# A change to a kernel

A Trainium2 kernel in raw Bass. Each change is traced through the code before it is run; then its result is given, and at the end why.

## The inputs

From the reference program:

~~~python
kernel_name = 'mk_decoder_postln_d1_seqx_r8_a140e9'
~~~

The reference program's inputs, by name, type and shape:

~~~text
x: float32 [32, 100, 128]
ctx_1024: float32 [32, 1444, 128]
L0_attn_W_r: float32 [128, 128]
L0_attn_b_r: float32 [128]
L0_attn_W_k: float32 [128, 128]
L0_attn_b_k: float32 [128]
L0_attn_W_v: float32 [128, 128]
L0_attn_b_v: float32 [128]
L0_attn_W_g: float32 [128, 128]
L0_attn_b_g: float32 [128]
L0_attn_W_o: float32 [128, 128]
L0_attn_b_o: float32 [128]
L0_attn_decay: float32 [16, 1, 1]
L0_attn_eta: float32 [16, 1, 1]
L0_attn_time_mix_r: float32 [1, 1, 128]
L0_attn_time_mix_k: float32 [1, 1, 128]
L0_attn_time_mix_v: float32 [1, 1, 128]
L0_attn_time_mix_g: float32 [1, 1, 128]
L0_attn_gn_weight: float32 [128]
L0_attn_gn_bias: float32 [128]
L0_xattn_Wq: float32 [128, 128]
L0_xattn_bq: float32 [128]
L0_xattn_Wk: float32 [128, 128]
L0_xattn_bk: float32 [128]
L0_xattn_Wv: float32 [128, 128]
L0_xattn_bv: float32 [128]
L0_xattn_Wo: float32 [128, 128]
L0_xattn_bo: float32 [128]
L0_ffn_gate_w: float32 [8, 128]
L0_ffn_gate_b: float32 [8]
L0_ffn_w1: float32 [8, 128, 128]
L0_ffn_b1: float32 [8, 128]
L0_ffn_w2: float32 [8, 128, 128]
L0_ffn_b2: float32 [8, 128]
L0_ffn_w3: float32 [8, 128, 128]
L0_ffn_b3: float32 [8, 128]
~~~

## The kernel

This version passes the check below. Parts that the changes do not touch are left out, as marked.

~~~python
from contextlib import ExitStack
import concourse.bass as bass
from concourse import mybir
F32 = mybir.dt.float32
BF16 = mybir.dt.bfloat16
I32 = mybir.dt.int32
U32 = mybir.dt.uint32
ALU = mybir.AluOpType
ACT = mybir.ActivationFunctionType
AX = mybir.AxisListType
RMAX = bass.bass_isa.ReduceOp.max
B, T, C = 32, 100, 128
H, D = 16, 8
S = 1444
E, TOPK = 8, 2
G = 4
NG = B // G
GT = G * T
# ... lines 19 to 28 left out
UC = 4 * 2 * T
KC = (482, 482, 480)
NU = KT * UNITS
SS = 3
# ... lines 33 to 40 stand in the diff
    return LAST if t == KT - 1 else 128
def build(nc, xT, xn, ctxT, Wrkvg, brkvg, mix, WoT, vec_c, bias_t, dec_in, eta_in,
          Wq, Wk, Wv, Wxo, gate_wT, gate_b, dec_all_in, headsel_in, w1, w2, w3, b12, b3, ident_in, iota_in, out):
    with ExitStack() as ctx:
        def sb(name, shape, dt=F32):
            return ctx.enter_context(nc.sbuf_tensor(name, shape, dt))
        def sem(name):
            return ctx.enter_context(nc.semaphore(name))
# ... lines 49 to 52 left out
        ident = sb("ident", [128, 128])
        iota = sb("iota", [128, E])
# ... lines 55 to 69 left out
        gw_s = sb("gw_s", [C, E])
        gb_s = sb("gb_s", [T, E])
        eps_s = sb("eps_s", [128, 1])
        x1 = sb("x1", [T, B + 1, C])
# ... lines 74 to 78 left out
        kabs = sb("kabs", [C, 4])
# ... lines 80 to 82 left out
        def view(off, n, shape=None, dt=F32, rows=128, **dims):
            v = arena[0:rows, off:off + n]
            if dt != F32:
                v = v.bitcast(dt)
            return v
        at = [0]
        def carve(n):
            o = at[0]
            at[0] += n
            assert at[0] <= 39000, at[0]
            return o
# ... lines 94 to 110 left out
        xin = [view(carve(G * C), G * C, rows=T).rearrange("p (b n) -> p b n", b=G) for _ in range(2)]
        attT = view(carve(GT), GT)
        osum = view(carve(G * C), G * C, rows=T).rearrange("p (b n) -> p b n", b=G)
        x1T = view(carve(GT), GT)
        qres = view(carve(GT), GT)
        qpart = view(carve(3 * GT // 2), 3 * GT // 2, dt=BF16).rearrange("p (s n) -> p s n", s=3)
        bst = view(carve(64), 64)
        at[0] = 0
        ctx_s = [view(carve(S), S) for _ in range(2)]
        kres = view(carve(KC[0]), KC[0])
        kpart = view(carve(3 * S // 2), 3 * S // 2, dt=BF16).rearrange("p (s n) -> p s n", s=3)
        kst = [view(carve(PAIRS * S // 2), PAIRS * S // 2, dt=BF16, rows=ROWS).rearrange("p (h n) -> p h n", h=PAIRS)
               for _ in range(2)]
        qst = [view(carve(PAIRS * T), PAIRS * T, dt=BF16, rows=ROWS).rearrange(
            "p (h e t) -> p h e t", h=PAIRS, e=2) for _ in range(2)]
        vst = [view(carve(KT * 256), KT * 256).rearrange("p (k h n) -> p k h n", k=KT, h=PAIRS) for _ in range(2)]
        pexp = [view(carve(UC), UC) for _ in range(SS)]
        dif = [view(carve(UC), UC) for _ in range(2)]
# ... lines 129 to 131 left out
        rden = view(carve(H), H, rows=T)
        attn = view(carve(C), C, rows=T).rearrange("p (h d) -> p h d", h=H)
        attnT = view(carve(T), T)
# ... lines 135 to 155 stand in the diff
        mixed_w = sem("mixed_w")
        xg_zero = sem("xg_zero")
        xg_in = [sem(f"xg_in{i}") for i in range(2)]
# ... lines 159 to 162 left out
        rkv_out = sem("rkv_out")
# ... lines 164 to 184 left out
        q_out = sem("q_out")
        ctx_in = [sem(f"ctx_in{i}") for i in range(2)]
        kpart_ready = sem("kpart_ready")
# ... lines 188 to 198 left out
        pv_done = sem("pv_done")
        stage2_set = sem("stage2_set")
        acc_copied = sem("acc_copied")
# ... lines 202 to 214 stand in the diff
        var3 = sem("var3")
        std3 = sem("std3")
        block = ctx.enter_context(nc.Block())
        NCONST = 19
        def passed(eng):
            eng.sem_inc(waits_passed, 1)
        def chained(eng, sm, base):
            n = [0]
            def link(ins):
                n[0] += 1
                ins.then_inc(sm, 1)
                eng.wait_ge(sm, base + n[0])
            return link, n
        N_STEP = 13
        @block.sync
        def _(sp):
            for dst, src in ((ident, ident_in), (iota, iota_in), (wrkvg, Wrkvg), (b_rkvg, brkvg), (mix_s, mix),
                             (wo_s, WoT), (vecc, vec_c), (bias_s, bias_t), (dec, dec_in),
                             (eta, eta_in), (wq_s, Wq), (wk_s, Wk), (wv_s, Wv), (wxo_s, Wxo), (gw_s, gate_wT),
                             (gb_s, gate_b), (dec_all, dec_all_in), (headsel, headsel_in)):
                sp.dma_start(dst[:], src).then_inc(consts_in, 16)
            sp.wait_ge(xg_zero, 1)
            with sp.Fori(0, NG // 2) as gg:
                for u in range(2):
# ... lines 239 to 241 left out
                    sp.dma_start(xg[u][:, :, 1:T + 1], xT[:, bass.ds(g * G, G), :]).then_inc(xg_in[u], 16)
                    sp.wait_ge(gated, g + 2)
                    passed(sp)
                    sp.dma_start(rkv_d[bass.ds(g * G, G)].rearrange("b t n -> t b n"),
                                 nat[u][:, :, 0:3 * C]).then_inc(rkv_out, 16)
            sp.wait_ge(rkv_out, 16 * NG + 16)
# ... lines 248 to 255 left out
            with sp.Fori(0, NG // 2) as gg:
                for u in range(2):
# ... lines 258 to 266 left out
                    sp.dma_start(qparts_d[:, :, bass.ds(g * GT, GT)].rearrange("s c n -> c s n"),
                                 qpart[:, :, :]).then_inc(q_out, 16)
                    sp.wait_ge(q_out, 16 * (g + 1) + 16)
# ... lines 270 to 273 left out
            def move_parts(b, src, u):
                o = 0
                for i, w in enumerate(KC):
                    sp.wait_ge(kpart_ready, b * 3 + i + 1)
# ... lines 278 to 287 left out
                passed(sp)
# ... lines 289 to 295 left out
            def around(b, u, nxt, src):
                if nxt is not None:
                    sp.wait_ge(chore_posted, PRO + NCH * b)
                    passed(sp)
                    load_ctx(nxt, u)
                sp.wait_ge(scored, NU * b + 1)
                passed(sp)
                move_parts(b + 1, src, 1 - u)
            with sp.Fori(0, B // 2 - 1) as i:
# ... lines 305 to 307 left out
            around(B - 1, 1, None, 0)
            sp.wait_ge(kst_in[0], 16 * 3 * SLOTS * (B // 2 + 1))
            sp.wait_ge(y_ready, B)
# ... lines 311 to 317 stand in the diff
                    sp.wait_ge(out_ready, g + 1)
# ... lines 319 to 325 stand in the diff
            with pe.Fori(0, NG // 2) as gg:
                for u in range(2):
                    g = gg * 2 + u
                    pe.wait_ge(xg_in[u], 16 * (gg + 1))
# ... lines 330 to 335 left out
            with pe.Fori(0, NG // 2) as gg:
                for u in range(2):
                    g = gg * 2 + u
                    pe.wait_ge(natw_in[u], 32 * (gg + 1))
                    pe.wait_ge(dve_c, g * 4 + 1)
                    for b in range(G):
                        last = nc.tensor.transpose(ps[:, 0, b * T:(b + 1) * T], natw[u][:, b, :], ident[0:T, 0:T])
# ... lines 343 to 353 left out
                    nc.tensor.matmul(ps[:, 3, 0:GT], wq_s[:], x1T[:, :], start=True, stop=True).then_inc(pe_c, 1)
# ... lines 355 to 363 left out
            def bound():
                return nc.tensor.matmul(ps[0:1, 7, 0:H], kbound[:], headsel[:], start=True, stop=True)
            def sums():
# ... lines 367 to 412 left out
            def attention(b, u):
# ... lines 414 to 417 left out
                with pe.If(flag):
# ... lines 419 to 426 left out
                    for n in range(NU):
# ... lines 428 to 434 left out
                        for at, name in CHORES:
                            if at == n:
                                chore(b, u, name)
                with pe.Else():
                    pe.sem_inc(score1, NU)
                    for n in range(NU):
# ... lines 441 to 446 left out
                        for at, name in CHORES:
                            if at == n:
                                chore(b, u, name)
            pe.wait_ge(stage2_set, 2)
# ... lines 451 to 457 stand in the diff
                    pe.wait_ge(kbound_ready, 1)
                    last = bound()
# ... lines 460 to 462 left out
            with pe.Fori(0, B // 2) as i:
# ... lines 464 to 467 left out
            for name in ("sums", "attn", "out"):
                i = CHORE[name] - CHORE["sums"]
# ... lines 470 to 472 left out
                if name == "sums":
                    last = sums()
                elif name == "attn":
                    last = nc.tensor.transpose(ps[:, 7, 0:T], attn[:, :, :], ident[0:T, 0:T])
# ... lines 477 to 507 stand in the diff
            nc.scalar.activation(dec[:], dec[:], ACT.Sigmoid).then_inc(sig_done, 1)
            nc.scalar.activation(eta[:], eta[:], ACT.Sigmoid).then_inc(sig_done, 1)
            nc.scalar.activation(dec_all[:], dec_all[:], ACT.Sigmoid).then_inc(clip_sig, 1)
            with act.Fori(0, NG // 2) as gg:
                for u in range(2):
                    g = gg * 2 + u
# ... lines 514 to 518 left out
            nc.scalar.activation(nrm[:, :, :], nrm[:, :, :], ACT.Sqrt).then_inc(sqrt_done, 1)
            act.wait_ge(clip_flag, 1)
            may_clip = act.value_load(flags[0:1, 0:1], min_val=0, max_val=1)
            with act.If(may_clip):
                with act.Fori(0, T) as t:
                    act.wait_ge(step_ss, t + 1)
                    nc.scalar.activation(small[:, 8:12], small[:, 4:8], ACT.Sqrt, scale=1.0 / MAXN ** 2
                                         ).then_inc(step_n, 1)
            with act.Else():
                def minus_v(t, u):
                    nc.scalar.activation(prod[u][:, :, :, D], rkv[:, bass.ds(t, 1), 64:96].rearrange(
# ... lines 530 to 543 left out
            nc.scalar.activation(small[:, 80:84], small[:, 64:72].rearrange("p (h n) -> p h n", n=2)[:, :, 1],
                                 ACT.Sqrt, bias=eps_s[:]).then_inc(std_ready, 1)
            with act.Fori(0, NG) as g:
                act.wait_ge(var_ready, g + 2)
                nc.scalar.activation(bst[0:T, 40:44], bst[0:T, 32:40].rearrange("p (h n) -> p h n", n=2)[:, :, 1],
                                     ACT.Sqrt, bias=eps_s[0:T]).then_inc(std_ready, 1)
            def exps(b, u):
                act.wait_ge(flag_ready, b + 1)
                passed(act)
                flag = act.value_load(flags[0:1, 1 + u:2 + u], min_val=0, max_val=1)
                with act.If(flag):
                    for n in range(NU):
# ... lines 556 to 558 left out
                        nc.scalar.activation(pexp[n % SS][0:m, :], dif[n % 2][0:m, :], ACT.Exp,
                                             scale=float(D) ** -0.5).then_inc(exp_done, 1)
                with act.Else():
                    for n in range(NU):
# ... lines 563 to 565 left out
                        nc.scalar.activation(pexp[n % SS][0:m, :].rearrange("p (a n) -> p a n", a=2),
                                             ps[0:m, 2 * (n % SS):2 * (n % SS) + 2, 0:400], ACT.Exp,
                                             scale=float(D) ** -0.5).then_inc(exp_done, 1)
# ... lines 569 to 591 stand in the diff
            may_clip = pool.value_load(flags[0:1, 0:1], min_val=0, max_val=1)
            with pool.If(may_clip):
                pool.sem_inc(rprod_ready, 1)
            with pool.Else():
                with pool.Fori(0, T // 2) as i:
                    for u in range(2):
                        t = 2 * i + u
                        pool.wait_ge(recur, (t + 1) * STEPS + 1)
                        nc.gpsimd.tensor_tensor(
                            rprod.rearrange("p (h i j) -> p h i j", h=4, i=D),
                            state[1 - u].rearrange("p (h i j) -> p h i j", h=4, i=D),
                            rkv[:, bass.ds(t, 1), 0:32].rearrange("p o (h d) -> p (o h) d", d=D).unsqueeze(
                                2).broadcast_to([128, 4, D, D]), ALU.mult).then_inc(rprod_ready, 1)
            def maxima(b, u):
                pool.wait_ge(flag_ready, b + 1)
                passed(pool)
                flag = pool.value_load(flags[0:1, 1 + u:2 + u], min_val=0, max_val=1)
                with pool.If(flag):
                    pool.wait_ge(rmax_ready, b + 1)
                    passed(pool)
                    nc.gpsimd.partition_all_reduce(amax[:, :], rmax[:, :], 128, RMAX).then_inc(amax_ready, 1)
                with pool.Else():
                    pool.sem_inc(amax_ready, 1)
            with pool.Fori(0, B // 2) as i:
                maxima(2 * i, 0)
                maxima(2 * i + 1, 1)
        @block.vector
        def _(dve):
# ... lines 620 to 626 stand in the diff
            dve.sem_inc(exp_done, NU)
            link, n = chained(dve, chain, 0)
            for u in range(2):
                link(V.memset(xg[u][:, :, 0:1], 0.0))
            link(V.memset(eps_s[:], 1e-5))
            link(V.memset(rkv[:, T:T + 1, :], 0.0))
            link(V.memset(rprod[:, :], 0.0))
            link(V.memset(x1[:, 0, :], 0.0))
# ... lines 635 to 637 left out
            link(V.tensor_scalar(mixc_s[:], mix_s[:], -1.0, 1.0, ALU.mult, ALU.add))
            V.tensor_tensor(w_now[:, :, :], wrkvg[:, :, :], mix_s[:].unsqueeze(2).broadcast_to([C, 4, C]),
                            ALU.mult).then_inc(mixed_w, 1)
            V.tensor_tensor(w_prev[:, :, :], wrkvg[:, :, :], mixc_s[:].unsqueeze(2).broadcast_to([C, 4, C]),
                            ALU.mult).then_inc(mixed_w, 1)
            with dve.Fori(0, NG // 2) as gg:
                for u in range(2):
                    g = gg * 2 + u
                    dve.wait_ge(proj_done, g + 2)
                    dve.wait_ge(rkv_out, 16 * g + 16)
                    V.tensor_tensor(nat[u][:, :, :], ps[0:T, 4 * u:4 * u + 4, :],
                                    b_rkvg[:].unsqueeze(1).broadcast_to([T, G, 512]), ALU.add).then_inc(bias_done, 1)
                    dve.wait_ge(sig_done, 2 * g + 4)
                    V.tensor_tensor(gate[:, bass.ds(g * G, G), :], nat[u][:, :, 3 * C:4 * C], gsig[:, :, :],
                                    ALU.mult).then_inc(gated, 1)
# ... lines 653 to 667 left out
            V.tensor_reduce(nrm[:, :, :], sq[:, :, :].rearrange("p t (h d) -> p t h d", d=D), AX.X,
                            ALU.add).then_inc(sq_done, 1)
# ... lines 670 to 688 left out
            dve.sem_inc(recur, 1)
            dve.wait_ge(clip_flag, 1)
            may_clip = dve.value_load(flags[0:1, 0:1], min_val=0, max_val=1)
            with dve.If(may_clip):
                pr4 = prod[0][:, :, :, 0:D]
                with dve.Fori(0, T) as t:
# ... lines 695 to 703 left out
                    dve.sem_inc(step_ss, 1)
# ... lines 705 to 711 left out
            with dve.Else():
                def read_out(t):
                    return V.tensor_reduce(vec_of(wkv, t, 0), rprod.rearrange("p (h i j) -> p h i j", h=4, i=D),
                                           AX.X, ALU.add).then_inc(recur, 1)
                with dve.Fori(0, T // 2) as i:
                    for u in range(2):
# ... lines 718 to 720 left out
                        V.tensor_tensor(prod[u][:, :, :, 0:D], st4[u], over_i(vec_of(rkv, t, 32)),
                                        ALU.mult).then_inc(recur, 1)
                        dve.wait_ge(act_recur, 2 * t + 1)
                        dve.wait_ge(recur, at_step + 1)
                        V.tensor_reduce(pred, prod[u][:, :, :, :], AX.X, ALU.add).then_inc(recur, 1)
                        dve.wait_ge(recur, at_step + 2)
                        V.tensor_tensor(up4, over_j(pred), over_i(vec_of(ke, t, 0)), ALU.mult).then_inc(recur, 1)
# ... lines 728 to 731 left out
                        V.tensor_tensor(state[1 - u][:, :], decayed[:, :], upd[:, :], ALU.subtract).then_inc(recur, 1)
# ... lines 733 to 755 left out
            with dve.Fori(0, NG // 2) as gg:
                for u in range(2):
# ... lines 758 to 760 left out
                    V.tensor_scalar(attT[:, :], ps[:, 0, 0:GT], vecc[:, 0:1], vecc[:, 1:2], ALU.mult,
                                    ALU.add).then_inc(dve_c, 1)
# ... lines 763 to 784 left out
                    V.tensor_copy(x1T[:, :], ps[:, 2, 0:GT]).then_inc(dve_c, 1)
                    dve.wait_ge(pe_c, g * 4 + 4)
                    dve.wait_ge(q_out, 16 * g + 16)
# ... lines 788 to 794 left out
                    dve.sem_inc(qpart_ready, 1)
                    dve.sem_inc(dve_c, 1)
                    assert n[0] == n_c, n
            base2 = n_pre + n_norm + NG * n_c
            link, n = chained(dve, chain, base2)
# ... lines 800 to 806 left out
            base2 += n[0]
            dve.sem_inc(stage2_set, 2)
            n_k, n_bound, n_sums = 3, 1, 2
            def take_k(b, i, posted, base):
                link, n = chained(dve, chain, base)
                o, w = sum(KC[:i]), KC[i]
                p = ps[:, 7, 0:w]
                hi, mid, lo = (kpart[:, j, o:o + w] for j in range(3))
                if not isinstance(b, int):
                    dve.wait_ge(kpart_out, 16 * (3 * b + i - 2))
                dve.wait_ge(chore_posted, posted)
# ... lines 818 to 828 stand in the diff
                    dve.wait_ge(chain, base + n_k + 1)
                    V.tensor_tensor(kbound[:], kabs[:, 3:4], qabs[:, bass.ds(b, 1)], ALU.mult
                                    ).then_inc(kbound_ready, 1)
            def take_bound(b, u, posted, base):
                dve.wait_ge(chore_posted, posted)
                V.tensor_reduce(clip_test[0:1, 0, 0:1], ps[0:1, 7, 0:H], AX.X, ALU.max).then_inc(chain, 1)
                dve.wait_ge(chain, base + 1)
                if not isinstance(b, int):
                    dve.wait_ge(amax_ready, b)
                V.tensor_scalar(flags[0:1, 1 + u:2 + u], clip_test[0:1, 0, 0:1], SCORE_BOUND * float(D) ** 0.5,
                                None, ALU.is_gt).then_inc(flag_ready, 1)
                dve.wait_ge(flag_ready, b + 1)
                dve.sem_inc(chore_taken, 1)
            def take_v(b, u, i, posted):
                dve.wait_ge(chore_posted, posted)
                if not isinstance(b, int):
                    dve.wait_ge(pv_done, NU * (b - 1) + 4)
                dst = vst[u].rearrange("p k h (e n) -> p (k h e) n", e=2)
                src = ps[:, 7, :].rearrange("p (k n) -> p k n", n=D)
                if i < 2:
                    V.tensor_copy(dst[:, 64 * i:64 * i + 64, 0:D], src).then_inc(chore_taken, 1)
                else:
                    V.tensor_copy(dst[:, 128:176, 0:D], src[:, 0:48, :])
                    V.tensor_copy(dst[0:LAST, 176:192, 0:D], src[0:LAST, 48:64, :]).then_inc(chore_taken, 1)
# ... lines 853 to 855 left out
            def take_sums(posted, base):
# ... lines 857 to 863 left out
                V.tensor_tensor(attn[:, :, :], attn[:, :, :], bias_s[:, 1, :].rearrange("p (h d) -> p h d", d=D),
                                ALU.add).then_inc(chore_taken, 1)
# ... lines 866 to 868 left out
            def take_out(b, posted):
                dve.wait_ge(chore_posted, posted)
                xb = x1[:, bass.ds(b, 1), :].rearrange("p o n -> p (o n)")
                V.tensor_tensor(xb, ps[0:T, 7, 0:C], xb, ALU.add).then_inc(chore_taken, 1)
# ... lines 873 to 887 left out
            def attention(b, u, base):
# ... lines 889 to 892 left out
                with dve.If(flag):
                    for n in range(NU):
                        un, m = n % 2, rows_of(n // 2)
                        dve.wait_ge(score1, NU * b + n + 1)
                        src = ps[0:m, 2 * (n % SS):2 * (n % SS) + 2, 0:400]
                        dst = rmax[0:m, un * UC:(un + 1) * UC].rearrange("p (a n) -> p a n", a=2)
                        if n < UNITS:
                            V.tensor_copy(dst, src).then_inc(score1_read, 1)
                        else:
                            dve.wait_ge(score1_read, NU * b + n - 1)
                            V.tensor_tensor(dst, src, dst, ALU.max).then_inc(score1_read, 1)
                    dve.wait_ge(score1_read, NU * (b + 1))
                    dve.sem_inc(rmax_ready, 1)
                    dve.wait_ge(amax_ready, b + 2)
                    for n in range(NU):
# ... lines 908 to 910 left out
                        V.tensor_tensor(dif[un][0:m, :].rearrange("p (a n) -> p a n", a=2),
                                        ps[0:m, 2 * (n % SS):2 * (n % SS) + 2, 0:400],
                                        amax[0:m, un * UC:(un + 1) * UC].rearrange("p (a n) -> p a n", a=2),
                                        ALU.subtract).then_inc(dif_ready, 1)
                        for at, name in CHORES:
                            if at == n:
                                chore(b, u, name, base)
                with dve.Else():
                    dve.sem_inc(score1_read, NU)
                    dve.sem_inc(rmax_ready, 1)
                    dve.sem_inc(dif_ready, NU)
                    for _, name in CHORES:
# ... lines 923 to 931 stand in the diff
                attention(2 * i + 1, 1, i * (2 * n_b) + base2 + n_b)
            base2 += B * n_b
            copy_sums(B)
            take_sums(PRO + NCH * B + 1, base2)
            take_attn(PRO + NCH * B + 2)
# ... lines 937 to 1008 stand in the diff
    from concourse.bass_utils import run_bass_kernel_spmd
    a = {k: np.asarray(v) for k, v in inputs.items()}
    A, X, F = "L0_attn_", "L0_xattn_", "L0_ffn_"
    def wide(v, n):
        return np.ascontiguousarray(np.broadcast_to(v, (n,) + v.shape))
# ... lines 1014 to 1016 left out
    arrays = {
# ... lines 1018 to 1021 left out
        "brkvg": wide(np.concatenate([a[A + "b_" + c] for c in "rkvg"]), T),
        "mix": tm,
        "WoT": np.ascontiguousarray(a[A + "W_o"].T),
        "vec_c": np.stack([a[A + "gn_weight"], a[A + "gn_bias"], a[X + "bq"], a[X + "bk"]], 1),
        "bias_t": wide(np.stack([a[A + "b_o"], a[X + "bv"][by_head], a[X + "bo"], a[X + "bo"]]), T),
        "dec_in": np.repeat(a[A + "decay"].reshape(NQ, Q4), B, 0),
        "eta_in": np.repeat(a[A + "eta"].reshape(NQ, Q4), B, 0),
        "Wq": a[X + "Wq"], "Wk": a[X + "Wk"], "Wv": a[X + "Wv"], "Wxo": a[X + "Wo"][by_head],
        "gate_wT": np.ascontiguousarray(a[F + "gate_w"].T),
        "gate_b": wide(a[F + "gate_b"], T),
        "dec_all_in": np.stack([a[A + "decay"].reshape(H), a[A + "eta"].reshape(H)])[None],
# ... lines 1033 to 1039 stand in the diff
    nc = bacc.Bacc("TRN2", target_bir_lowering=False, num_devices=1)
    args = [nc.dram_tensor(n + "_dram", v.shape, mybir.dt.from_np(v.dtype), kind="ExternalInput").ap()
            for n, v in arrays.items()]
# ... lines 1043 to 1046 left out
~~~

## The check

Each version is built for the chip and then run in the instruction-level simulator with its race detector on. The run must end, and the outputs must be finite and agree with the reference within bounds. A version can fail by a data race, a semaphore race, a deadlock, NaN or inf, wrong values, a read of memory that it has not written, or a refusal by the build. The simulator fills memory that was never written with NaN and refuses most reads of bytes that still belong to an earlier tile.

## Change 1, to the kernel above

~~~diff
--- before.py
+++ after.py
@@ -33,8 +33,8 @@
 MAXN = (D ** 0.5) * 2.0
 SCORE_BOUND = 64.0
 STEPS = 5
-CHORES = ((1, "k0"), (4, "k1"), (7, "k2"), (9, "bound"), (11, "v0"), (13, "v1"), (15, "v2"), (17, "sums"),
-          (19, "attn"), (21, "out"))
+CHORES = ((1, "k0"), (5, "k1"), (9, "k2"), (11, "v0"), (14, "bound"), (15, "v1"), (17, "v2"), (19, "sums"),
+          (21, "attn"), (22, "out"))
 NCH = len(CHORES)
 CHORE = {name: i for i, (_, name) in enumerate(CHORES)}
 def rows_of(t):
@@ -135,21 +135,14 @@
         at[0] = 0
         wexp = [view(carve(E * C), E * C).rearrange("p (e n) -> p e n", e=E) for _ in range(3)]
         b12_s = view(carve(2 * E), 2 * E).rearrange("p (l e) -> p l e", l=2)
-        b3_s = view(carve(E * C), E * C, rows=T).rearrange("p (e n) -> p e n", e=E)
-        x2 = view(carve(G * C), G * C, rows=T).rearrange("p (b n) -> p b n", b=G)
-        x2T = view(carve(GT), GT)
-        h1 = [view(carve(GT), GT) for _ in range(2)]
-        h2 = [view(carve(GT), GT) for _ in range(2)]
-        lg = view(carve(G * E), G * E, rows=T).rearrange("p (b e) -> p b e", b=G)
-        pr = view(carve(G * E), G * E, rows=T).rearrange("p (b e) -> p b e", b=G)
-        top = view(carve(G * 8), G * 8, rows=T).rearrange("p (b e) -> p b e", b=G)
+        b3_s = view(carve(C), C, rows=E)
+        x2, fin, pr, cw = ([view(carve(G * k), G * k, rows=T).rearrange("p (b n) -> p b n", b=G) for _ in range(2)]
+                           for k in (C, C, E, E))
+        x2T, h1, h2 = ([view(carve(GT), GT) for _ in range(2)] for _ in range(3))
+        cwT = [view(carve(GT), GT, rows=E) for _ in range(2)]
+        lg, top, topf, oh = (view(carve(G * E), G * E, rows=T).rearrange("p (b e) -> p b e", b=G) for _ in range(4))
         topi = view(carve(G * 8), G * 8, rows=T, dt=U32).rearrange("p (b e) -> p b e", b=G)
-        topf = view(carve(G * 8), G * 8, rows=T).rearrange("p (b e) -> p b e", b=G)
-        oh = view(carve(G * E), G * E, rows=T).rearrange("p (b e) -> p b e", b=G)
-        cw = view(carve(G * E), G * E, rows=T).rearrange("p (b e) -> p b e", b=G)
-        h3 = view(carve(G * C), G * C, rows=T).rearrange("p (b n) -> p b n", b=G)
-        fin = [view(carve(G * C), G * C, rows=T).rearrange("p (b n) -> p b n", b=G) for _ in range(2)]
-        sm3 = view(carve(64), 64)
+        sm3 = view(carve(128), 128, rows=T)
         ps = ctx.enter_context(nc.psum_tensor("ps", [128, 8, 512], F32))
         consts_in = sem("consts_in")
         experts_in = sem("experts_in")
@@ -202,13 +195,24 @@
         kbound_ready = sem("kbound_ready")
         flag_ready = sem("flag_ready")
         y_ready = sem("y_ready")
-        pe3 = sem("pe3")
-        dve3 = sem("dve3")
-        act3 = sem("act3")
-        h2_used = sem("h2_used")
+        x2_ready = sem("x2_ready")
+        x2T_posted = sem("x2T_posted")
+        x2T_ready = sem("x2T_ready")
+        logits_posted = sem("logits_posted")
+        logits_ready = sem("logits_ready")
+        gate_exp = sem("gate_exp")
+        cw_ready = sem("cw_ready")
+        cwT_posted = sem("cwT_posted")
+        cwT_ready = sem("cwT_ready")
+        base_posted = sem("base_posted")
+        h1_posted = sem("h1_posted")
+        h1_ready = sem("h1_ready")
+        h2_posted = sem("h2_posted")
+        h2_ready = sem("h2_ready")
+        h3_posted = sem("h3_posted")
+        h3_used = sem("h3_used")
         out_done = sem("out_done")
         PRO = 7
-        D3, A3, P3 = 3 + E, 1 + 2 * E, 2 + 3 * E
         out_ready = sem("out_ready")
         waits_passed = sem("waits_passed")
         ch3 = sem("ch3")
@@ -311,7 +315,7 @@
             for dst, src in zip(wexp, (w1, w2, w3)):
                 sp.dma_start(dst[:, :, :], src.rearrange("e d o -> d e o")).then_inc(experts_in, 16)
             sp.dma_start(b12_s[:, :, :], b12).then_inc(experts_in, 16)
-            sp.dma_start(b3_s[:, :, :], b3).then_inc(experts_in, 16)
+            sp.dma_start(b3_s[:, :], b3).then_inc(experts_in, 16)
             with sp.Fori(0, NG // 2) as gg:
                 for u in range(2):
                     g = gg * 2 + u
@@ -319,7 +323,7 @@
                     passed(sp)
                     sp.dma_start(out[bass.ds(g * G, G)].rearrange("b t n -> t b n"), fin[u][:, :, :]
                                  ).then_inc(out_done, 16)
-            sp.wait_ge(out_done, 16 * NG + 16)
+            sp.wait_ge(out_done, 16 * (NG + 2))
         @block.tensor
         def _(pe):
             pe.wait_ge(mixed_w, 2)
@@ -451,7 +455,7 @@
             for n in range(2):
                 pv(1, n, 1, 0)
             pe.wait_ge(ctx_in[0], 16)
-            for i, name in enumerate(("k0", "k1", "k2", "bound", "v0", "v1", "v2")):
+            for i, name in enumerate(("k0", "k1", "k2", "v0", "bound", "v1", "v2")):
                 if i:
                     pe.wait_ge(chore_taken, i)
                 if name == "bound":
@@ -477,31 +481,67 @@
                 else:
                     last = nc.tensor.matmul(ps[0:T, 7, 0:C], attnT[:, :], wxo_s[:], start=True, stop=True)
                 last.then_inc(chore_posted, 1)
+            def transposed(g, u):
+                pe.wait_ge(x2_ready, g + 1)
+                for b in range(G):
+                    last = nc.tensor.transpose(ps[:, 0, b * T:(b + 1) * T], x2[u][:, b, :], ident[0:T, 0:T])
+                last.then_inc(x2T_posted, 1)
+            def logits(g, u):
+                pe.wait_ge(x2T_ready, g + 1)
+                for b in range(G):
+                    last = nc.tensor.matmul(ps[0:T, 1, b * E:(b + 1) * E], x2T[u][:, b * T:(b + 1) * T], gw_s[:],
+                                            start=True, stop=True)
+                last.then_inc(logits_posted, 1)
+            def weighted_bias(g, u, part):
+                if part == 0:
+                    pe.wait_ge(cw_ready, g + 1)
+                    for b in range(G):
+                        last = nc.tensor.transpose(ps[0:E, 0, b * T:(b + 1) * T], cw[u][:, b, :], ident[0:T, 0:T])
+                    last.then_inc(cwT_posted, 1)
+                else:
+                    pe.wait_ge(cwT_ready, g + 1)
+                    passed(pe)
+                    for b in range(G):
+                        last = nc.tensor.matmul(ps[0:T, 1, b * C:(b + 1) * C], cwT[u][:, b * T:(b + 1) * T],
+                                                b3_s[:, :], start=True, stop=True)
+                    last.then_inc(base_posted, 1)
+            def layer1(g, u, e):
+                pe.wait_ge(h1_ready, g * E + e - 1 + 2)
+                nc.tensor.matmul(ps[:, 2 + e % 2, 0:GT], wexp[0][:, e, :], x2T[u][:, :], start=True,
+                                 stop=True).then_inc(h1_posted, 1)
+            def layer2(g, u, e):
+                pe.wait_ge(h1_ready, g * E + e + 1 + 2)
+                nc.tensor.matmul(ps[:, 4 + e % 2, 0:GT], wexp[1][:, e, :], h1[e % 2][:, :], start=True,
+                                 stop=True).then_inc(h2_posted, 1)
+            def layer3(g, u, e):
+                pe.wait_ge(h2_ready, g * E + e + 1)
+                pe.wait_ge(h3_used, g * E + e - 1 + 2)
+                for b in range(G):
+                    last = nc.tensor.matmul(ps[0:T, 6 + e % 2, b * C:(b + 1) * C], h2[e % 2][:, b * T:(b + 1) * T],
+                                            wexp[2][:, e, :], start=True, stop=True)
+                last.then_inc(h3_posted, 1)
+            def experts(g, u, last):
+                for e in range(E + 2):
+                    if e < E:
+                        layer1(g, u, e)
+                    if 1 <= e <= E:
+                        layer2(g, u, e - 1)
+                    if e >= 2:
+                        layer3(g, u, e - 2)
+                    if e < 2:
+                        weighted_bias(g, u, e)
+                    if e == 4 and not last:
+                        transposed(g + 1, 1 - u)
+                    if e == 5 and not last:
+                        logits(g + 1, 1 - u)
             pe.wait_ge(experts_in, 16 * 5)
-            with pe.Fori(0, NG) as g:
-                pe.wait_ge(dve3, g * D3 + 1)
-                for b in range(G):
-                    last = nc.tensor.transpose(ps[:, 0, b * T:(b + 1) * T], x2[:, b, :], ident[0:T, 0:T])
-                last.then_inc(pe3, 1)
-                pe.wait_ge(dve3, g * D3 + 2)
-                for b in range(G):
-                    last = nc.tensor.matmul(ps[0:T, 1, b * E:(b + 1) * E], x2T[:, b * T:(b + 1) * T], gw_s[:],
-                                            start=True, stop=True)
-                last.then_inc(pe3, 1)
-                for e in range(E):
-                    k = e % 2
-                    nc.tensor.matmul(ps[:, 2 + k, 0:GT], wexp[0][:, e, :], x2T[:, :], start=True,
-                                     stop=True).then_inc(pe3, 1)
-                    pe.wait_ge(act3, g * A3 + 2 + 2 * e)
-                    nc.tensor.matmul(ps[:, 4 + k, 0:GT], wexp[1][:, e, :], h1[k][:, :], start=True,
-                                     stop=True).then_inc(pe3, 1)
-                    pe.wait_ge(act3, g * A3 + 3 + 2 * e)
-                    if e >= 2:
-                        pe.wait_ge(dve3, g * D3 + 3 + e - 1)
-                    for b in range(G):
-                        last = nc.tensor.matmul(ps[0:T, 6 + k, b * C:(b + 1) * C], h2[k][:, b * T:(b + 1) * T],
-                                                wexp[2][:, e, :], start=True, stop=True)
-                    last.then_inc(pe3, 1)
+            transposed(0, 0)
+            logits(0, 0)
+            with pe.Fori(0, NG // 2 - 1) as gg:
+                experts(gg * 2, 0, False)
+                experts(gg * 2 + 1, 1, False)
+            experts(NG - 2, 0, False)
+            experts(NG - 1, 1, True)
         @block.scalar
         def _(act):
             act.wait_ge(consts_in, 16 * 18)
@@ -569,23 +609,38 @@
             with act.Fori(0, B // 2) as i:
                 exps(2 * i, 0)
                 exps(2 * i + 1, 1)
-            with act.Fori(0, NG) as g:
-                act.wait_ge(var3, 2 * g + 1)
-                nc.scalar.activation(sm3[0:T, 40:44], sm3[0:T, 32:40].rearrange("p (h n) -> p h n", n=2)[:, :, 1],
+            def std(k):
+                nc.scalar.activation(sm3[:, 40:44], sm3[:, 32:40].rearrange("p (h n) -> p h n", n=2)[:, :, 1],
                                      ACT.Sqrt, bias=eps_s[0:T]).then_inc(std3, 1)
-                act.wait_ge(dve3, g * D3 + 3)
-                nc.scalar.activation(pr[:, :, :], lg[:, :, :], ACT.Exp).then_inc(act3, 1)
-                for e in range(E):
-                    k = e % 2
-                    act.wait_ge(pe3, g * P3 + 3 + 3 * e)
-                    nc.scalar.activation(h1[k][:, :], ps[:, 2 + k, 0:GT], ACT.Relu, bias=b12_s[:, 0, e:e + 1]
-                                         ).then_inc(act3, 1)
-                    act.wait_ge(pe3, g * P3 + 4 + 3 * e)
-                    nc.scalar.activation(h2[k][:, :], ps[:, 4 + k, 0:GT], ACT.Relu, bias=b12_s[:, 1, e:e + 1]
-                                         ).then_inc(act3, 1)
-                act.wait_ge(var3, 2 * g + 2)
-                nc.scalar.activation(sm3[0:T, 44:48], sm3[0:T, 32:40].rearrange("p (h n) -> p h n", n=2)[:, :, 1],
-                                     ACT.Sqrt, bias=eps_s[0:T]).then_inc(std3, 1)
+            def gate_exps(g, u):
+                act.wait_ge(logits_ready, g + 1)
+                nc.scalar.activation(pr[u][:, :, :], lg[:, :, :], ACT.Exp).then_inc(gate_exp, 1)
+            def relus(g, u, last):
+                for e in range(E + 1):
+                    if e < E:
+                        act.wait_ge(h1_posted, g * E + e + 1)
+                        nc.scalar.activation(h1[e % 2][:, :], ps[:, 2 + e % 2, 0:GT], ACT.Relu,
+                                             bias=b12_s[:, 0, e:e + 1]).then_inc(h1_ready, 1)
+                    if e >= 1:
+                        act.wait_ge(h2_posted, g * E + e)
+                        act.wait_ge(h3_posted, g * E + e - 2 + 2)
+                        nc.scalar.activation(h2[(e - 1) % 2][:, :], ps[:, 4 + (e - 1) % 2, 0:GT], ACT.Relu,
+                                             bias=b12_s[:, 1, e - 1:e]).then_inc(h2_ready, 1)
+                    if e == 4 and not last:
+                        act.wait_ge(var3, 2 * g + 2)
+                        std(0)
+                if not last:
+                    gate_exps(g + 1, 1 - u)
+                act.wait_ge(var3, 2 * g + 3 if not last else 2 * g + 2)
+                std(1)
+            act.wait_ge(var3, 1)
+            std(0)
+            gate_exps(0, 0)
+            with act.Fori(0, NG // 2 - 1) as gg:
+                relus(gg * 2, 0, False)
+                relus(gg * 2 + 1, 1, False)
+            relus(NG - 2, 0, False)
+            relus(NG - 1, 1, True)
         @block.gpsimd
         def _(pool):
             pool.wait_ge(clip_flag, 1)
@@ -620,7 +675,7 @@
             V = nc.vector
             for freed in (proj_done, qpart_ready, bias_done, dve_c, gated):
                 dve.sem_inc(freed, 1)
-            for stored in (rkv_out, q_out, out_done):
+            for stored in (rkv_out, q_out, out_done, out_done):
                 dve.sem_inc(stored, 16)
             for freed in (pv_done, amax_ready, rprod_ready):
                 dve.sem_inc(freed, 1)
@@ -818,11 +873,10 @@
                 link(V.tensor_scalar(hi, p, vecc[:, 3:4], None, ALU.add))
                 V.scalar_tensor_tensor(kres[:, 0:w], p, vecc[:, 3:4], hi, ALU.add, ALU.subtract
                                        ).then_inc(chore_taken, 1)
-                link(V.tensor_reduce(kabs[:, i:i + 1], hi, AX.X, ALU.max, apply_absolute_value=True))
                 dve.wait_ge(chore_taken, posted)
                 link(V.tensor_copy(mid, kres[:, 0:w]))
                 V.tensor_tensor(lo, kres[:, 0:w], mid, ALU.subtract).then_inc(kpart_ready, 1)
-                dve.wait_ge(kpart_ready, b * 3 + i + 1)
+                link(V.tensor_reduce(kabs[:, i:i + 1], hi, AX.X, ALU.max, apply_absolute_value=True))
                 assert n[0] == n_k
                 if i == 2:
                     V.tensor_reduce(kabs[:, 3:4], kabs[:, 0:3], AX.X, ALU.max).then_inc(chain, 1)
@@ -923,9 +977,10 @@
                         chore(b, u, name, base)
             for i in range(3):
                 take_k(0, i, i + 1, base2 + n_k * i)
-            take_bound(0, 0, 4, base2 + 3 * n_k + 1)
-            for i in range(3):
-                take_v(0, 0, i, 5 + i)
+            take_v(0, 0, 0, 4)
+            take_bound(0, 0, 5, base2 + 3 * n_k + 1)
+            take_v(0, 0, 1, 6)
+            take_v(0, 0, 2, 7)
             base2 += 3 * n_k + 1 + n_bound
             with dve.Fori(0, B // 2) as i:
                 attention(2 * i, 0, i * (2 * n_b) + base2)
@@ -937,72 +992,106 @@
             take_out(B, PRO + NCH * B + 3)
             dve.wait_ge(chore_taken, PRO + NCH * B + 3)
             dve.sem_inc(y_ready, B)
-            def layernorm(link, src, dst, k, g, col):
+            def stats(link, src):
                 for b in range(G):
-                    last = V.bn_stats(sm3[0:T, 6 * b:6 * b + 6], src[:, b, :])
+                    last = V.bn_stats(sm3[:, 6 * b:6 * b + 6], src(b))
                 link(last)
                 passed(dve)
                 for b in range(G):
-                    last = V.bn_aggr(sm3[0:T, 32 + 2 * b:34 + 2 * b], sm3[0:T, 6 * b:6 * b + 6])
+                    last = V.bn_aggr(sm3[:, 32 + 2 * b:34 + 2 * b], sm3[:, 6 * b:6 * b + 6])
                 last.then_inc(var3, 1)
-                dve.wait_ge(std3, 2 * g + k)
-                link(V.reciprocal(sm3[0:T, 48:52], sm3[0:T, col:col + 4]))
+            def normalise(link, src, dst, done):
+                dve.wait_ge(std3, done)
+                link(V.reciprocal(sm3[:, 48:52], sm3[:, 40:44]))
                 for b in range(G):
-                    last = V.tensor_scalar(dst[:, b, :], src[:, b, :], sm3[0:T, 32 + 2 * b:33 + 2 * b],
-                                           sm3[0:T, 48 + b:49 + b], ALU.subtract, ALU.mult)
+                    last = V.tensor_scalar(dst[:, b, :], src(b), sm3[:, 32 + 2 * b:33 + 2 * b],
+                                           sm3[:, 48 + b:49 + b], ALU.subtract, ALU.mult)
                 return last
-            n_3 = 26
-            dve.wait_ge(experts_in, 16 * 5)
-            with dve.Fori(0, NG // 2) as gg:
-                for u in range(2):
-                    g = gg * 2 + u
-                    link, n = chained(dve, ch3, g * n_3)
-                    link(V.tensor_copy(h3[:, :, :], x1[:, bass.ds(g * G + 1, G), :]))
-                    layernorm(link, h3, x2, 1, g, 40).then_inc(dve3, 1)
-                    dve.wait_ge(pe3, g * P3 + 1)
-                    V.tensor_copy(x2T[:, :], ps[:, 0, 0:GT]).then_inc(dve3, 1)
-                    dve.wait_ge(pe3, g * P3 + 2)
+            def wide(v, n):
+                return v.unsqueeze(2).broadcast_to([T, G, n])
+            def prepare(link, g, u, part, done):
+                def src(b):
+                    return x1[:, bass.ds(g * G + 1 + b, 1), :].rearrange("p o n -> p (o n)")
+                if part == 0:
+                    stats(link, src)
+                elif part == 1:
+                    normalise(link, src, x2[u], done).then_inc(x2_ready, 1)
+                elif part == 2:
+                    dve.wait_ge(x2T_posted, g + 1)
+                    V.tensor_copy(x2T[u][:, :], ps[:, 0, 0:GT]).then_inc(x2T_ready, 1)
+                elif part == 3:
+                    dve.wait_ge(logits_posted, g + 1)
                     link(V.tensor_tensor(lg[:, :, :], ps[0:T, 1, 0:G * E].rearrange("p (b e) -> p b e", b=G),
                                          gb_s[:].unsqueeze(1).broadcast_to([T, G, E]), ALU.add))
-                    link(V.tensor_reduce(sm3[0:T, 52:56], lg[:, :, :], AX.X, ALU.max))
-                    V.tensor_tensor(lg[:, :, :], lg[:, :, :], sm3[0:T, 52:56].unsqueeze(2).broadcast_to([T, G, E]),
-                                    ALU.subtract).then_inc(dve3, 1)
-                    dve.wait_ge(act3, g * A3 + 1)
-                    link(V.tensor_reduce(sm3[0:T, 52:56], pr[:, :, :], AX.X, ALU.add))
-                    link(V.reciprocal(sm3[0:T, 56:60], sm3[0:T, 52:56]))
-                    link(V.tensor_tensor(pr[:, :, :], pr[:, :, :],
-                                         sm3[0:T, 56:60].unsqueeze(2).broadcast_to([T, G, E]), ALU.mult))
+                    link(V.tensor_reduce(sm3[:, 52:56], lg[:, :, :], AX.X, ALU.max))
+                    V.tensor_tensor(lg[:, :, :], lg[:, :, :], wide(sm3[:, 52:56], E), ALU.subtract
+                                    ).then_inc(logits_ready, 1)
+                elif part == 4:
+                    dve.wait_ge(gate_exp, g + 1)
+                    link(V.tensor_reduce(sm3[:, 52:56], pr[u][:, :, :], AX.X, ALU.add))
+                    link(V.reciprocal(sm3[:, 56:60], sm3[:, 52:56]))
+                    link(V.tensor_tensor(pr[u][:, :, :], pr[u][:, :, :], wide(sm3[:, 56:60], E), ALU.mult))
                     passed(dve)
                     for b in range(G):
-                        last = V.max(top[:, b, :], pr[:, b, :])
+                        last = V.max(top[:, b, :], pr[u][:, b, :])
                     link(last)
                     passed(dve)
                     for b in range(G):
-                        last = V.max_index(topi[:, b, :], top[:, b, :], pr[:, b, :])
+                        last = V.max_index(topi[:, b, :], top[:, b, :], pr[u][:, b, :])
                     link(last)
                     link(V.tensor_copy(topf[:, :, :], topi[:, :, :]))
                     iob = iota[0:T, :].unsqueeze(1).broadcast_to([T, G, E])
-                    for k in range(TOPK):
-                        dst = cw if k == 0 else oh
-                        link(V.tensor_tensor(dst[:, :, :], topf[:, :, k:k + 1].broadcast_to([T, G, E]), iob,
-                                             ALU.is_equal))
-                        link(V.tensor_tensor(dst[:, :, :], dst[:, :, :], pr[:, :, k:k + 1].broadcast_to([T, G, E]),
-                                             ALU.mult))
-                    link(V.tensor_tensor(cw[:, :, :], cw[:, :, :], oh[:, :, :], ALU.add))
-                    for e in range(E):
-                        k = e % 2
-                        dve.wait_ge(pe3, g * P3 + 5 + 3 * e)
-                        link(V.tensor_tensor(h3[:, :, :], ps[0:T, 6 + k, :].rearrange("p (b n) -> p b n", b=G),
-                                             b3_s[:, e, :].unsqueeze(1).broadcast_to([T, G, C]), ALU.add))
-                        for b in range(G):
-                            last = V.scalar_tensor_tensor(x2[:, b, :], h3[:, b, :], cw[:, b, e:e + 1], x2[:, b, :],
-                                                          ALU.mult, ALU.add)
-                        last.then_inc(dve3, 1)
-                        dve.wait_ge(dve3, g * D3 + 4 + e)
-                    dve.wait_ge(out_done, 16 * g + 16)
-                    layernorm(link, x2, fin[u], 2, g, 44).then_inc(out_ready, 1)
-                    dve.wait_ge(out_ready, g + 1)
+                    for k, dst in enumerate((cw[u], oh)):
+                        last = V.tensor_tensor(dst[:, :, :], topf[:, :, k:k + 1].broadcast_to([T, G, E]), iob,
+                                               ALU.is_equal)
+                    link(last)
+                    for k, dst in enumerate((cw[u], oh)):
+                        last = V.tensor_tensor(dst[:, :, :], dst[:, :, :], pr[u][:, :, k:k + 1].broadcast_to(
+                            [T, G, E]), ALU.mult)
+                    link(last)
+                    V.tensor_tensor(cw[u][:, :, :], cw[u][:, :, :], oh[:, :, :], ALU.add).then_inc(cw_ready, 1)
+                elif part == 5:
+                    dve.wait_ge(cwT_posted, g + 1)
+                    V.tensor_copy(cwT[u][:, :], ps[0:E, 0, 0:GT]).then_inc(cwT_ready, 1)
+                else:
+                    dve.wait_ge(base_posted, g + 1)
+                    link(V.tensor_tensor(x2[u][:, :, :], ps[0:T, 1, :].rearrange("p (b n) -> p b n", b=G),
+                                         x2[u][:, :, :], ALU.add))
+            n_3 = 15
+            n_pro = 12
+            def group(g, u, last_one):
+                link, n = chained(dve, ch3, g * n_3 + n_pro)
+                prepare(link, g, u, 5, 0)
+                prepare(link, g, u, 6, 0)
+                for e in range(E):
+                    dve.wait_ge(h3_posted, g * E + e + 1 + 2)
+                    if e:
+                        dve.wait_ge(h3_used, g * E + e + 2)
+                    for b in range(G):
+                        last = V.scalar_tensor_tensor(x2[u][:, b, :], ps[0:T, 6 + e % 2, b * C:(b + 1) * C],
+                                                      cw[u][:, b, e:e + 1], x2[u][:, b, :], ALU.mult, ALU.add)
+                    last.then_inc(h3_used, 1)
+                    if e in (0, 1, 2, 3, 6) and not last_one:
+                        prepare(link, g + 1, 1 - u, min(e, 4), 2 * g + 2)
+                dve.wait_ge(h3_used, g * E + E + 2)
+                stats(link, lambda b: x2[u][:, b, :])
+                dve.wait_ge(out_done, 16 * g + 16)
+                normalise(link, lambda b: x2[u][:, b, :], fin[u], 2 * g + (2 if last_one else 3)
+                          ).then_inc(out_ready, 1)
+                if not last_one:
                     assert n[0] == n_3, n
+            for freed in (h1_ready, h3_used, h3_posted):
+                dve.sem_inc(freed, 2)
+            dve.wait_ge(experts_in, 16 * 5)
+            link, n = chained(dve, ch3, 0)
+            for part in range(5):
+                prepare(link, 0, 0, part, 1)
+            assert n[0] == n_pro, n
+            with dve.Fori(0, NG // 2 - 1) as gg:
+                group(gg * 2, 0, False)
+                group(gg * 2 + 1, 1, False)
+            group(NG - 2, 0, False)
+            group(NG - 1, 1, True)
 def kernel(**inputs):
     import numpy as np
     import concourse.bacc as bacc
@@ -1033,7 +1122,7 @@
         "headsel_in": np.repeat(np.eye(H, dtype=np.float32), D, 0),
         "w1": a[F + "w1"], "w2": a[F + "w2"], "w3": a[F + "w3"],
         "b12": np.ascontiguousarray(np.stack([a[F + "b1"], a[F + "b2"]]).transpose(2, 0, 1)),
-        "b3": wide(a[F + "b3"], T),
+        "b3": a[F + "b3"],
         "ident_in": np.eye(128, dtype=np.float32),
         "iota_in": wide(np.arange(E, dtype=np.float32), 128),
     }
~~~

### Trace

1. The hunks in order.
- CHORES: "bound" moves behind "v0", and positions shift (last is 22).
- Arena: b3_s becomes [8,128]; x2, fin, pr, cw, x2T, h1, h2 and cwT are pairs; sm3 has 128 columns.
- Semaphores: pe3, dve3, act3 and h2_used give way to sixteen named ones.
- SP: b3 load reshaped; final wait `16 * (NG + 2)`.
- PE: prologue order, then an expert pipeline on banks 0 to 7.
- ACT: `std`, `gate_exps`, `relus`.
- DVE: out_done is bumped twice; the kabs reduction in `take_k` moves; prologue reordered; `prepare` and `group` are new.
- Host: b3 is passed unbroadcast.

2. CHORES. NU is 24 (KT=12, two units), so position 22 is reached. NCH stays 10 and "sums" keeps index 7. PE posts k0,k1,k2,v0,bound,v1,v2; DVE takes posted values 1,2,3,4,5,6,7 in that order. `take_v` adds no chain count, so `take_bound(0, 0, 5, base2 + 3 * n_k + 1)` keeps its base. The bodies of both `chore` functions are left out, so any constant inside them cannot be judged.

3. take_k. The links are hi, mid, kabs: 3 = n_k. Is lo finished without its removed wait? The kabs instruction follows lo on the strict-FIFO DVE and its completion is waited for. SP sees kpart_ready only after lo, with hi and mid already linked. kabs[:,3:4] reads kabs after the link. Both PSUM reads are complete by chore_taken. That hunk holds.

4. Arena in words: 3072+16+128 = 3216; x2 and fin 2048; pr and cw 128; x2T, h1, h2 2400; cwT 800; lg, top, topf, oh 128; topi 32; sm3 128. The sum is 8880, far below 39000. It overlays ctx_s, kres, kpart and part of kst[0]. SP waits for kst_in[0] and y_ready before the expert loads, and DVE waits `experts_in, 16 * 5` before its first write there. PE's x2 reads follow x2_ready.

5. Chain counts. Prologue: stats 1, normalise 1, part 3 gives 2, part 4 gives reduce, reciprocal, multiply, max, max_index, copy, equal, multiply = 8. Total 12 = n_pro. A group has part 6 (1), the next group's 12, stats 1 and normalise 1 = 15 = n_3. Bases 12, 27, 42 follow.

6. var3 and std3. Prologue gives 1. In group 0, DVE preparation gives 2 and the final statistics give 3; ACT waits `2 * g + 2`, then `2 * g + 3`. Middle group 3: 8 and 9. Last group 7: 15 before it, 16 at its end, and both sides use 2g+2 = 16. sm3[:,40:44] is rewritten only after the next var3, after the reciprocal read it.

7. Expert counters. h1_ready starts at 2. layer1(0,0) asks 1, layer1(1) asks 2, layer2(0) asks 3, meaning relu1(0). layer1(2) asks 3, so bank 2 is free. For g=3,e=4, layer1 asks 29 = 2+27, exactly relu1 of global index 26, which is e-2. Can ACT's increments meet the first waits instead of DVE's bump? ACT needs h1_posted first, which follows the bump. h3_posted likewise: ACT asks 1 at e=1, and PE's layer3(0) needs the h2_ready that follows.
layer3(e) asks h3_used gE+e+1, two of them from the bump, so use e-2 is over and bank 6+e%2 is free. DVE asks h3_posted gE+e+3, layer3(e) itself. relu2(e-1) asks h3_posted gE+e, so layer3(e-3) has read that h2 slot. h1[e%2] is free because the preceding ACT trip waited for layer2(e-2). Bank 4+e%2 is safe through the h2_ready wait in layer3(e-2), issued earlier on PE.

8. Is there a cycle? At PE trip 4, `transposed(g + 1, 1 - u)` needs x2_ready, which needs DVE part 1 after e=1, which needs ACT's std(0) after relu2(3). That relu needs layer2(3), issued in trip 4 before the transpose, and h3_posted of layer3(1), trip 3. All are available. Trip 5: logits needs part 2 after e=2, posted in trip 4. Part 4 at e=6 needs gate_exp, after relu2(7), which needs layer2(7), trip 8, ahead of the layer3(6) that DVE already has. ACT then waits for the final var3, reached after layer3(7). It progresses; the last group skips the preparation on all three engines.

9. Banks 0 and 1. The cw transpose into bank 0 follows the x2T copy. The bias matmul into bank 1 follows cw_ready, later than the logits read. The next transpose follows cwT_ready from trip 1. The next logits follow x2T_ready, issued by DVE after part 6's link. No engines overlap there.

10. New operands. The cwT matmul has K=8 rows from partition 0 on both sides. The transpose output [8,100] uses ident[0:T,0:T]. `scalar_tensor_tensor` has one PSUM tensor and one SBUF tensor. cw is read after cwT_posted, so its producer is finished. Each bank-1 matmul has start=True and none accumulates. These are legal and written before use.

11. out_done. The start is now two bumps: `for stored in (rkv_out, q_out, out_done, out_done)`, so 32. SP per group: wait out_ready g+1, `passed(sp)`, issue the store of fin[u] with out_done +16. No wait on out_done stands in that SP loop; only the final one asks 160 = 32+128, a full total. DVE asks `dve.wait_ge(out_done, 16 * g + 16)` before overwriting fin[u].
g=0 asks 16 and g=1 asks 32, both met by bumps. g=2 asks 48, intended as store 0 complete. Is store 1 possibly in flight then? out_ready reached 2 at the end of group 1, so SP may already have issued it, and it was issued without waiting for store 0. Both add to the same semaphore, sixteen engine increments each. So 48 can be reached by, say, 10 from store 0 and 6 from store 1. The Trainium skill, on why a DMA increments by 16, warns of exactly this: two in-flight DMAs sharing one semaphore let the wait pass before the first is complete; it also states that completion is not FIFO per issuing engine.

12. Does anything else order store 0 before that write? Before the change the bump was 16, so g=2 asked for every store issued, 16+32 = 48. Now store 1 is surplus to the count. No other DVE, PE or ACT wait in groups 1 or 2 touches store completion. Groups 3 to 7 repeat it, for example g=5 asking 96 = 32+64 while the fifth store can contribute. The normalise write to fin[0] is thus guarded only by an ambiguous wait. Elapsed expert time makes wrong bytes unlikely, but that is not an ordering edge.

13. Weighing. Chains, PSUM banks, engine progress and space close. The remaining fault is the out_done wait at g=2, which increments of store 0 or store 1 can meet. A race detector should report it as a semaphore race, with a data race on fin as its companion. Wrong values are improbable because the transfers are short beside a group. The forecast is a semaphore race, with doubt over how strictly same-queue stores are treated and over the unseen chore bodies.

Verdict before the run: it fails with a semaphore race (chance of passing: 27 in 100).

### Result

The version failed with a semaphore race.

~~~text
SemaphoreRace: DVE (I-6002) waits for semaphore $171 out_done >= 48, which can be met by SP (I-494) (incremented it to 48) and also by SP (I-505) (incremented it to 64): on hardware the wait may pass after either.
~~~

## Trying a fix

Steps 11 and 12 of the trace already found it: SP (I-494) and SP (I-505) are two stores in flight on one `out_done`, and DVE (I-6002) asks 48 at g=2. A repair needs a count that only stores of the same `fin[u]` can raise; one semaphore per buffer keeps two stores open.

~~~diff
--- before.py
+++ after.py
@@ -212,5 +212,5 @@
         h3_posted = sem("h3_posted")
         h3_used = sem("h3_used")
-        out_done = sem("out_done")
+        out_done = [sem(f"out_done{i}") for i in range(2)]
         PRO = 7
         out_ready = sem("out_ready")
@@ -323,6 +323,7 @@
                     passed(sp)
                     sp.dma_start(out[bass.ds(g * G, G)].rearrange("b t n -> t b n"), fin[u][:, :, :]
-                                 ).then_inc(out_done, 16)
-            sp.wait_ge(out_done, 16 * (NG + 2))
+                                 ).then_inc(out_done[u], 16)
+            for u in range(2):
+                sp.wait_ge(out_done[u], 16 * (NG // 2 + 1))
         @block.tensor
         def _(pe):
@@ -676,5 +677,5 @@
             for freed in (proj_done, qpart_ready, bias_done, dve_c, gated):
                 dve.sem_inc(freed, 1)
-            for stored in (rkv_out, q_out, out_done, out_done):
+            for stored in (rkv_out, q_out, *out_done):
                 dve.sem_inc(stored, 16)
             for freed in (pv_done, amax_ready, rprod_ready):
@@ -1076,5 +1077,5 @@
                 dve.wait_ge(h3_used, g * E + E + 2)
                 stats(link, lambda b: x2[u][:, b, :])
-                dve.wait_ge(out_done, 16 * g + 16)
+                dve.wait_ge(out_done[u], 8 * (g - u) + 16)
                 normalise(link, lambda b: x2[u][:, b, :], fin[u], 2 * g + (2 if last_one else 3)
                           ).then_inc(out_ready, 1)
~~~

With g = 2gg + u the wait asks 16gg + 16: the bump plus every earlier store of `fin[u]`. The next store of that buffer needs `out_ready` from the write behind this wait, so its increments come after it. The final waits ask 80 = 16 + 4 * 16 on each semaphore, the full totals. The patch adds one semaphore. What remains is a fault behind this one, for instance in the unseen chore bodies; a pass is likely. Chance of passing: 84 in 100.

The patched version passed the check.

The run confirms the whole patch; the new semaphore, bumps and waits were tested together, not alone. The patched version was not run on a chip. It cures the fault and gives up nothing: one store per `fin` slot may still be in flight. One sentence before the run is too strict: "A repair needs a count that only stores of the same `fin[u]` can raise". Going back to one bump on the shared semaphore would also remove the race, since the wait would again count every issued store, but it would give up the second store in flight. DVE's starting bump also raises each of the new semaphores; the waits count it.

## Why change 1 failed

The deciding rule for a wait for at least a count is that an increment it did not count is safe when ordered after the wait, or after the increments that it counted. Store 1's increments at g=2 are ordered after neither. The Trainium skill's DMA page supplies the second half: completion is not FIFO per issuing engine. With one bump, the wait counted both issued stores and left no surplus.

By that page a chip is exposed too: `normalise` could overwrite `fin[0]` while store 0 still reads it. The time of a whole group makes that unlikely (not run).

The trace in hindsight. Steps 11 and 12 decided the case and hold in their reading of the order. One detail in step 11 is false: "sixteen engine increments each". The store's slowest dimension is 100 on both sides, so by the Trainium skill's DMA page it runs on ten engines: ten engine increments, and six written at once by the sequencer. The total stays 16, and store 1's immediate six make an early pass easier.

The result settles step 13's doubt over same-queue stores: the checker does not order their increments. The companion data race on `fin` was not reported. Step 2 left the unseen `chore` bodies open; the patched version leaves CHORES alone and passes.

To carry over. When a DMA's starting credit is raised so that a second store may stay in flight, check whether each wait on the shared semaphore asks for fewer completions than may be issued. If so, a later store can meet it, unless that store's increments are ordered after the wait or after the increments that the wait counted. One semaphore for each buffer slot gives that order here, because the slot's next store follows the wait.
